# Transformer block: layer norm, state-space branch, softmax attention, top-2 gated experts

A Trainium2 kernel in raw Bass, and a series of changes to it. Each change is traced through the code, then its result is given.

The kernel handles eight batches of 512 tokens by 256 features; a plan table sorted by step number fills five instruction queues, one per engine, before anything is emitted. The fp32 operands of most matmuls are split into high and low parts; results that go through `bank` alternate over the two PSUM banks `FB`, while `SB`, `TB` and `OB` serve the attention scores, their transposed form and the value sums. The state-space kernel is built once by `krylov` and `response`, and `bias_tile` folds its step response `SR` into `Bt`, which the convolution of every batch reads. `SR` and `V0` are views of `th`, which later holds the Tanh result. Ordering comes from `Marks`: an instruction with a `tell` raises its queue's semaphore by 1, a DMA raises the semaphore passed to it by 16, and `emit` places a wait on the highest count needed per semaphore.

## The inputs

The reference program's inputs, by name, type and shape:

~~~text
L0_attn_x: float32 [8, 512, 256]
L0_attn_W_in: float32 [256, 512]
L0_attn_b_in: float32 [512]
L0_attn_conv_w: float32 [512, 1, 4]
L0_attn_conv_b: float32 [512]
L0_attn_A: float32 [16, 16]
L0_attn_Bp: float32 [16]
L0_attn_Cp: float32 [16]
L0_attn_Dp: float32 [1]
L0_attn_W_out: float32 [512, 256]
L0_attn_b_out: float32 [256]
L0_ffn_W_qkv: float32 [256, 768]
L0_ffn_b_qkv: float32 [768]
L0_ffn_W_gate: float32 [256, 8]
L0_ffn_b_gate: float32 [8]
L0_ffn_W_experts: float32 [8, 256, 256]
L0_ffn_b_experts: float32 [8, 256]
~~~

## The kernel

This version passes the check below.

~~~python
from contextlib import ExitStack
import concourse.bass as bass
from concourse import mybir
F32 = mybir.dt.float32
F32R = mybir.dt.float32r
ALU = mybir.AluOpType
ACT = mybir.ActivationFunctionType
AX = mybir.AxisListType
NB = 8
S = 512
D = 256
NG = 4 * NB
NI = 16 * NG
ST_LAG = 21
PV_LAG = ST_LAG + 3
NP = 6
NE = 8
class Marks:
    def __init__(self):
        self.at = {}
    def name(self, key, sem, value):
        assert key not in self.at, key
        self.at[key] = (sem, value)
class Queue:
    def __init__(self, marks, sem):
        self.marks, self.sem, self.count, self.ops = marks, sem, 0, []
    def do(self, fn, needs=(), tell=None):
        if tell is not None:
            self.count += 1
            self.marks.name(tell, self.sem, self.count)
        self.ops.append((fn, list(needs), self.sem if tell is not None else None, 1))
    def dma(self, fn, needs, tell, sem, counts):
        counts[sem.name] = counts.get(sem.name, 0) + 16
        self.marks.name(tell, sem, counts[sem.name])
        self.ops.append((fn, list(needs), sem, 16))
    def emit(self, eng):
        seen = {}
        for fn, needs, sem, inc in self.ops:
            most = {}
            for key in needs:
                s, v = self.marks.at[key]
                if v > most.get(s.name, (s, 0))[1]:
                    most[s.name] = (s, v)
            for s, v in most.values():
                if seen.get(s.name, 0) < v:
                    eng.wait_ge(s, v)
                    seen[s.name] = v
            ins = fn(eng)
            if sem is not None:
                ins.then_inc(sem, inc)
def program(nc, x, wqk, bqk, wvg, bv, bg, win, bin_, cw, cb, A, AT, Bp, Cp, Dp, wout, bout, wexp, bexp, out, kd, rd):
    ctx = ExitStack()
    with ctx:
        def sb(name, shape, dt=F32):
            return ctx.enter_context(nc.sbuf_tensor(name, shape, dt))
        def sem(name):
            return ctx.enter_context(nc.semaphore(name))
        PS = [ctx.enter_context(nc.psum_tensor(f"PS{i}", [128, 512], F32)) for i in range(8)]
        SB, TB, OB, FB = PS[0:2], PS[2:4], PS[4:6], PS[6:8]
        qst = sb("qst", [98, 3, 4, 512], F32R)
        kst = sb("kst", [98, 3, 4, 512], F32R)
        Pt = sb("Pt", [128, NP, 512])
        qkh = sb("qkh", [128, 2, 512], F32R)
        qkl = sb("qkl", [128, 2, 512], F32R)
        wqkh = sb("wqkh", [128, 2, 512], F32R)
        wqkl = sb("wqkl", [128, 2, 512], F32R)
        wvh = sb("wvh", [128, 2, 264], F32R)
        wvl = sb("wvl", [128, 2, 264], F32R)
        winh = sb("winh", [128, 2, 512], F32R)
        winl = sb("winl", [128, 2, 512], F32R)
        wouth = sb("wouth", [128, 4, 256], F32R)
        woutl = sb("woutl", [128, 4, 256], F32R)
        weh = sb("weh", [128, 2, 2048], F32R)
        wel = sb("wel", [128, 2, 2048], F32R)
        Rh = sb("Rh", [128, 640], F32R)
        Rl = sb("Rl", [128, 640], F32R)
        Bt = sb("Bt", [128, 4, 512])
        V = sb("V", [128, 2, 4, 16, 17])
        acc = sb("acc", [128, 3, 4, 256])
        xTh = sb("xTh", [128, 2, 512], F32R)
        xTl = sb("xTl", [128, 2, 512], F32R)
        xn = sb("xn", [128, 4, 256])
        xh = sb("xh", [128, 1024], F32R)
        xl = sb("xl", [128, 1024], F32R)
        yh = sb("yh", [128, 2, 512], F32R)
        yl = sb("yl", [128, 2, 512], F32R)
        ys = sb("ys", [128, 2, 512])
        th = sb("th", [128, 512])
        ot = sb("ot", [128, 512])
        ident = sb("ident", [128, 128])
        bvb = sb("bvb", [128, 256])
        boutb = sb("boutb", [128, 256])
        bgb = sb("bgb", [128, 8])
        be = sb("be", [8, 256])
        cpad = sb("cpad", [128, 4, 8])
        cT = sb("cT", [8, 512])
        wr = sb("wr", [128, 8])
        mx = sb("mx", [128, 2, 16])
        mh = sb("mh", [16, 128], F32R)
        ml = sb("ml", [16, 128], F32R)
        st6 = sb("st6", [128, 4, 6])
        mv = sb("mv", [128, 4, 2])
        rs = sb("rs", [128, 4])
        ve = sb("ve", [128, 4])
        mhalf = sb("mhalf", [128, 4])
        rc = sb("rc", [128, 16])
        at = sb("at", [128, 256])
        bq = sb("bq", [128, 4])
        binc = sb("binc", [128, 4])
        cwc = sb("cwc", [128, 4, 4])
        cbc = sb("cbc", [128, 4])
        bw = sb("bw", [128, 4, 4])
        G = sb("G", [128, 10, 4, 8])
        g4 = sb("g4", [128, 6, 4])
        am = sb("am", [16, 2, 16])
        Pm = sb("Pm", [16, 2, 32])
        cpc = sb("cpc", [16, 1])
        V0 = th[0:16, :]
        kp = ys[0:1, :, :].rearrange("p a c -> p (a c)")[:, 0:768]
        dpc = sb("dpc", [1, 1])
        xhn = xh[:, :].rearrange("p (a c) -> p a c", a=4)
        xln = xl[:, :].rearrange("p (a c) -> p a c", a=4)
        zh = xh[:, :].rearrange("p (a c) -> p a c", a=2)
        zl = xl[:, :].rearrange("p (a c) -> p a c", a=2)
        Rraw = ys[:, :, :].rearrange("p a c -> p (a c)")[:, 0:640]
        onesf = ot[:, 0:128]
        marks = Marks()
        counts = {}
        PE, DV, AC, PO, SP = (Queue(marks, sem(f"s_{n}")) for n in ("pe", "dve", "act", "pool", "sp"))
        s_w = [sem(f"s_w{i}") for i in range(8)]
        s_c = [sem(f"s_c{i}") for i in range(13)]
        s_x = [sem(f"s_x{i}") for i in range(3)]
        s_st = [sem(f"s_st{i}") for i in range(3)]
        s_m = [sem(f"s_m{i}") for i in range(3)]
        s_k = sem("s_k")
        s_o = sem("s_o")
        def F(ap):
            return ap.bitcast(F32)
        def dma(q, dst, src, needs, tell, s):
            q.dma(lambda e: e.dma_start(dst, src), needs, tell, s, counts)
        def load_x(b, q=SP):
            dma(q, acc[:, b % 3, :, :], x[b].rearrange("(a p) d -> p a d", p=128),
                [("store", b - 3)] if b >= 3 else [[], [("wl", "we2")], [("wl", "out")]][b], ("x", b), s_x[b % 3])
        def kp_rows(w):
            return w.rearrange("(k p) n -> p k n", p=128)
        stages = [
            ("qk", Pt[:, 0:2, :], wqk, wqkh, wqkl, 1.0),
            ("vg", Pt[:, 2:4, :].rearrange("p a c -> p (a c)")[:, 0:528].rearrange("p (k n) -> p k n", k=2),
             wvg, wvh, wvl, 1.0),
            ("we0", Bt[:, 0:2, :], wexp[:, 0:512], weh[:, :, 0:512], wel[:, :, 0:512], 1.0),
            ("we1", Bt[:, 2:4, :], wexp[:, 512:1024], weh[:, :, 512:1024], wel[:, :, 512:1024], 1.0),
            ("in", Pt[:, 4:6, :], win, winh, winl, 1.0),
            ("out", acc[:, 2, :, :], wout, wouth, woutl, 0.5),
            ("we2", acc[:, 1, :, :].rearrange("p a c -> p (a c)").rearrange("p (k n) -> p k n", k=2),
             wexp[:, 1024:1536], weh[:, :, 1024:1536], wel[:, :, 1024:1536], 1.0),
            ("we3", xn[:, :, :].rearrange("p a c -> p (a c)").rearrange("p (k n) -> p k n", k=2),
             wexp[:, 1536:2048], weh[:, :, 1536:2048], wel[:, :, 1536:2048], 1.0),
        ]
        load_x(0)
        small = [
            (am[:, 0, :], A), (am[:, 1, :], AT), (V0[:, 0:1], Bp.rearrange("(p o) -> p o", o=1)),
            (cpc[:, :], Cp.rearrange("(p o) -> p o", o=1)), (dpc[:, :], Dp.rearrange("(p o) -> p o", o=1)),
            (bq[:, :], bqk), (bvb[:, :], bv), (bgb[:, :], bg),
            (binc[:, :], bin_), (cwc[:, :, :], cw), (cbc[:, :], cb), (boutb[:, :], bout),
        ]
        names = ["A", "AT", "Bp", "Cp", "Dp", "bq", "bv", "bg", "bin", "cw", "cb", "bout"]
        for n, (dst, src) in enumerate(small[:5]):
            dma(PO, dst, src, [], ("c", names[n]), s_c[n])
        for n, (key, stg, src, hi, lo, sc) in enumerate(stages[:7]):
            dma(SP if n % 2 == 0 else AC, stg, kp_rows(src), [], ("w", key), s_w[n])
            if n == 1:
                for i in (5, 6, 7):
                    dma(SP, small[i][0], small[i][1], [], ("c", names[i]), s_c[i])
        for i in range(8, 12):
            dma(SP, small[i][0], small[i][1], [], ("c", names[i]), s_c[i])
        dma(SP, be[:, :], bexp, [], ("c", "be"), s_c[12])
        PO.do(lambda e: e.memset(mhalf[:, :], -0.5), [], ("mhalf",))
        PO.do(lambda e: e.memset(ident[:, :], 0.0), [], ("id0",))
        PO.do(lambda e: e.affine_select(out=ident[:, :], in_=ident[:, :], compare_op=ALU.not_equal, fill=1.0,
                                        base=0, pattern=[[-1, 128]], channel_multiplier=1),
              [("id0",)], ("ident",))
        for k in range(8):
            PO.do(lambda e, k=k: e.memset(wr[:, k:k + 1], float(8 - k)), [], ("wr",) if k == 7 else None)
        PO.do(lambda e: e.memset(kp, 0.0), [], ("kp0",))
        PO.do(lambda e: e.memset(onesf, 1.0), [], ("ones",))
        PO.do(lambda e: e.memset(F(qst[64:96, :, :, :]), 0.0), [("ones",)], ("qpad",))
        PO.do(lambda e: e.memset(F(kst[64:96, :, :, :]), 0.0), [("qpad",)], ("kpad",))
        PO.do(lambda e: e.memset(F(kst[96:98, :, :, :]), -1.0), [("kpad",)], ("kneg",))
        PO.do(lambda e: e.memset(V[:, :, :, :, 16:17], 1.0), [("kneg",)], ("vone",))
        for i in range(2):
            DV.do(lambda e, i=i: e.memset(OB[i][:, :], 0.0), [], ("oz", i))
        def split(n, eng):
            key, stg, src, hi, lo, sc = stages[n]
            AC.do(lambda e: e.activation(hi[:, :, :] if key[0:2] != "we" else hi, stg, ACT.Copy, scale=sc),
                  [("w", key)], ("wh", key))
            h = hi[:, :, :] if key[0:2] != "we" else hi
            lw = lo[:, :, :] if key[0:2] != "we" else lo
            if sc != 1.0:
                for a in range(4):
                    eng.do(lambda e, a=a: e.scalar_tensor_tensor(out=lw[:, a, :], in0=stg[:, a, :], scalar=sc,
                                                                 in1=F(h)[:, a, :], op0=ALU.mult,
                                                                 op1=ALU.subtract),
                           [("wh", key)], ("wl", key) if a == 3 else None)
            else:
                eng.do(lambda e: e.tensor_tensor(lw, stg, F(h), ALU.subtract), [("wh", key)], ("wl", key))
        def ln_stats(b, a):
            xa = acc[:, b % 3, a, :]
            DV.do(lambda e: e.bn_stats(st6[:, a, :], xa), [("x", b)], ("bn", b, a))
            DV.do(lambda e: e.bn_aggr(mv[:, a, :], st6[:, a, :]),
                  [("bn", b, a)] + ([("xn", b - 1, a)] if b else []), ("ag", b, a))
            if a == 3:
                DV.do(lambda e: e.tensor_scalar(ve[:, :], mv[:, :, 1], 1e-5, None, ALU.add),
                      [("ag", b, i) for i in range(4)], ("ve", b))
                PO.do(lambda e: e.tensor_tensor(rs[:, :], ve[:, :], mhalf[:, :], ALU.pow),
                      [("ve", b), ("mhalf",)], ("rs", b))
        def ln_norm(b, a):
            xa = acc[:, b % 3, a, :]
            DV.do(lambda e: e.tensor_scalar(xn[:, a, :], xa, mv[:, a, 0:1], rs[:, a:a + 1],
                                            ALU.subtract, ALU.mult),
                  [("rs", b)] + ([("xl", b - 1, a), ("T", b - 1, 1)] if b else []), ("xn", b, a))
            free = [("Y", b - 1, 3)] if b else []
            PO.do(lambda e: e.tensor_copy(xhn[:, a, :], xn[:, a, :]), [("xn", b, a)] + free, ("xh", b, a))
            PO.do(lambda e: e.tensor_tensor(xln[:, a, :], xn[:, a, :], F(xhn[:, a, :]), ALU.subtract),
                  [("xh", b, a)], ("xl", b, a))
            PO.do(lambda e: e.tensor_tensor(xa, xa, boutb[:, :], ALU.add), [("xn", b, a), ("c", "bout")],
                  ("ax", b, a))
        fill = {"n": 0, "read": [[], []]}
        def bank():
            i = fill["n"] % 2
            fill["n"] += 1
            needs, fill["read"][i] = fill["read"][i], []
            return i, FB[i], needs
        def three(P, pairs, tell, needs, start=True, stop=True):
            n = 3 * len(pairs)
            k = 0
            for (lh, ll), (rh, rl) in pairs:
                for u, v in ((lh, rh), (ll, rh), (lh, rl)):
                    PE.do(lambda e, u=u, v=v, k=k: e.matmul(P, u, v, start=(start and k == 0),
                                                            stop=(stop and k == n - 1)),
                          needs if k == 0 else [], tell if k == n - 1 else None)
                    k += 1
        def unit_T(b, f):
            i, P, needs = bank()
            for a in range(4):
                PE.do(lambda e, a=a: e.transpose(P[:, 128 * a:128 * a + 128], xn[:, a, 128 * f:128 * f + 128],
                                                 ident[:, :]),
                      needs + [("xn", b, a), ("ident",)], ("T", b, f) if a == 3 else None)
            free = [("M", b - 1, 15), ("QK", b - 1, 1, 1)] if b else []
            AC.do(lambda e: e.copy(xTh[:, f, :], P[:, :]), [("T", b, f)] + free, ("xTh", b, f))
            DV.do(lambda e: e.tensor_tensor(xTl[:, f, :], P[:, :], F(xTh[:, f, :]), ALU.subtract),
                  [("xTh", b, f)], ("xTl", b, f))
            fill["read"][i] = [("xTl", b, f)]
        def xT_ready(b):
            return [("xTh", b, 0), ("xTh", b, 1), ("xTl", b, 0), ("xTl", b, 1)]
        def unit_V(b, a):
            i, P, needs = bank()
            ts = slice(128 * a, 128 * a + 128)
            three(P[:, 0:264], [((xTh[:, f, ts], xTl[:, f, ts]), (wvh[:, f, :], wvl[:, f, :])) for f in range(2)],
                  ("V", b, a), needs + xT_ready(b) + [("wh", "vg"), ("wl", "vg")])
            DV.do(lambda e: e.tensor_tensor(V[:, b % 2, a, :, 0:16],
                                            P[:, 0:256].rearrange("p (h d) -> p h d", h=16),
                                            bvb[:, :].rearrange("p (h d) -> p h d", h=16), ALU.add),
                  [("V", b, a), ("c", "bv")] + ([("PV", 64 * (b - 2) + 63)] if b >= 2 else []), ("Vs", b, a))
            DV.do(lambda e: e.tensor_tensor(G[:, 0, a, :], P[:, 256:264], bgb[:, :], ALU.add),
                  [("V", b, a), ("c", "bg")] + ([("g", b - 1, "c")] if b else []), ("lg", b, a))
            fill["read"][i] = [("Vs", b, a), ("lg", b, a)]
            if a == 3:
                gate(b)
        def gate(b):
            def bc(v):
                return v.unsqueeze(2).to_broadcast([128, 4, 8])
            def step(key, fn, needs):
                DV.do(fn, [("g", b, k) for k in needs], ("g", b, key))
            DV.do(lambda e: e.tensor_reduce(g4[:, 0, :], G[:, 0, :, :], AX.X, ALU.max),
                  [("lg", b, a) for a in range(4)], ("g", b, "m"))
            step("s", lambda e: e.tensor_tensor(G[:, 1, :, :], G[:, 0, :, :], bc(g4[:, 0, :]), ALU.subtract), ["m"])
            AC.do(lambda e: e.activation(G[:, 2, :, :], G[:, 1, :, :], ACT.Exp), [("g", b, "s")], ("g", b, "e"))
            step("z", lambda e: e.tensor_reduce(g4[:, 1, :], G[:, 2, :, :], AX.X, ALU.add), ["e"])
            step("r", lambda e: e.reciprocal(g4[:, 2, :], g4[:, 1, :]), ["z"])
            step("g", lambda e: e.tensor_tensor(G[:, 3, :, :], G[:, 2, :, :], bc(g4[:, 2, :]), ALU.mult), ["r"])
            src, val = 3, "g"
            wrb = wr[:, :].unsqueeze(1).to_broadcast([128, 4, 8])
            for r in range(2):
                step(f"x{r}", lambda e, src=src: e.tensor_reduce(g4[:, 3, :], G[:, src, :, :], AX.X, ALU.max),
                     [val] if r == 0 else [val, "q0"])
                step(f"q{r}", lambda e, src=src: e.tensor_tensor(G[:, 4, :, :], G[:, src, :, :],
                                                                 bc(g4[:, 3, :]), ALU.is_ge),
                     [f"x{r}"] + (["k0"] if r else []))
                DV.do(lambda e: e.tensor_tensor(G[:, 5, :, :], G[:, 4, :, :], wrb, ALU.mult),
                      [("g", b, f"q{r}"), ("wr",)], ("g", b, f"w{r}"))
                step(f"y{r}", lambda e: e.tensor_reduce(g4[:, 4, :], G[:, 5, :, :], AX.X, ALU.max), [f"w{r}"])
                step(f"k{r}", lambda e, r=r: e.tensor_tensor(G[:, 6 + r, :, :], G[:, 5, :, :], bc(g4[:, 4, :]),
                                                             ALU.is_equal), [f"y{r}"])
                if r == 0:
                    step("d", lambda e: e.scalar_tensor_tensor(out=G[:, 8, :, :], in0=G[:, 6, :, :], scalar=-2.0,
                                                               in1=G[:, 3, :, :], op0=ALU.mult, op1=ALU.add),
                         ["k0"])
                    src, val = 8, "d"
            step("t", lambda e: e.tensor_tensor(G[:, 9, :, :], G[:, 6, :, :], G[:, 7, :, :], ALU.add), ["k1"])
            free = [("M", b - 1, 15), ("g", b - 1, "u"), ("Ms", b - 1, 15)] if b else []
            DV.do(lambda e: e.tensor_tensor(cpad[:, :, :], G[:, 3, :, :], G[:, 9, :, :], ALU.mult),
                  [("g", b, "t")] + free, ("g", b, "c"))
        def unit_C(b):
            i, P, needs = bank()
            for a in range(4):
                PE.do(lambda e, a=a: e.transpose(P[0:8, 128 * a:128 * a + 128], cpad[:, a, :], ident[:, :]),
                      needs + [("g", b, "c"), ("ident",)] if a == 0 else [], ("g", b, "u") if a == 3 else None)
            DV.do(lambda e: e.tensor_copy(cT[:, :], P[0:8, :]),
                  [("g", b, "u")] + ([("O", b - 1, 0, 1)] if b else []), ("cT", b))
            fill["read"][i] = [("cT", b)]
        def unit_QK(b, half, w):
            i, P, needs = bank()
            m = 2 * w + half
            cs = slice(128 * m, 128 * m + 128)
            three(P[:, :], [((wqkh[:, f, cs], wqkl[:, f, cs]), (xTh[:, f, :], xTl[:, f, :])) for f in range(2)],
                  ("QK", b, half, w), needs + xT_ready(b) + [("wh", "qk"), ("wl", "qk")])
            g = 4 * b + 2 * half
            free = [("st", g - 1, k) for k in range(8)] if g else []
            AC.do(lambda e: e.activation(qkh[:, w, :], P[:, :], ACT.Identity, bias=bq[:, m:m + 1]),
                  [("QK", b, half, w), ("c", "bq")] + free, ("qkh", b, half, w))
            DV.do(lambda e: e.scalar_tensor_tensor(out=qkl[:, w, :], in0=P[:, :], scalar=bq[:, m:m + 1],
                                                   in1=F(qkh[:, w, :]), op0=ALU.add, op1=ALU.subtract),
                  [("qkh", b, half, w), ("c", "bq")] + free, ("qkl", b, half, w))
            fill["read"][i] = [("qkl", b, half, w)]
        def unit_Z(b, f):
            i, P, needs = bank()
            fs = slice(128 * f, 128 * f + 128)
            k = 0
            for c, (lo, n, r) in enumerate(((0, 512, 128), (128, 384, 128), (256, 256, 128), (256, 256, 0))):
                for u, v in ((xhn, Rh), (xln, Rh), (xhn, Rl)):
                    PE.do(lambda e, c=c, lo=lo, n=n, r=r, u=u, v=v, k=k: e.matmul(
                        P[:, lo:lo + n], u[:, c, fs], v[:, r:r + n], start=(k == 0), stop=(k == 11)),
                        needs + [("xh", b, 3), ("xl", b, 3), ("Rh",), ("Rl",)] if k == 0 else [],
                        ("Z", b, f) if k == 11 else None)
                    k += 1
            fill["read"][i] = [("zl", b, f)]
            if f == 1:
                for g in range(2):
                    j = (i + 1 + g) % 2
                    Q = FB[j]
                    AC.do(lambda e, g=g, Q=Q: e.copy(zh[:, g, :], Q[:, :]), [("Z", b, 0), ("Z", b, 1)],
                          ("zh", b, g))
                    DV.do(lambda e, g=g, Q=Q: e.tensor_tensor(zl[:, g, :], Q[:, :], F(zh[:, g, :]), ALU.subtract),
                          [("zh", b, g)], ("zl", b, g))
        def unit_Y(b, d):
            i, P, needs = bank()
            ds = slice(128 * d, 128 * d + 128)
            three(P[:, :], [((winh[:, f, ds], winl[:, f, ds]), (zh[:, f, :], zl[:, f, :])) for f in range(2)],
                  ("Y", b, d), needs + [("zh", b, 0), ("zh", b, 1), ("zl", b, 0), ("zl", b, 1),
                                        ("wh", "in"), ("wl", "in")])
            y = ys[:, d % 2, :]
            prev = ("y", b, d - 2) if d >= 2 else (("y", b - 1, d + 2) if b else ("s_ready",))
            DV.do(lambda e: e.scalar_tensor_tensor(out=y, in0=P[:, :], scalar=cwc[:, d, 3:4], in1=Bt[:, d, :],
                                                   op0=ALU.mult, op1=ALU.add),
                  [("Y", b, d), ("B", d), prev, ("c", "cw")], ("v", b, d, 0))
            for s in (1, 2, 3):
                DV.do(lambda e, s=s: e.scalar_tensor_tensor(out=y[:, s:512], in0=P[:, 0:512 - s],
                                                            scalar=cwc[:, d, 3 - s:4 - s], in1=y[:, s:512],
                                                            op0=ALU.mult, op1=ALU.add),
                      [("v", b, d, s - 1)], ("v", b, d, s))
            fill["read"][i] = [("v", b, d, 3)]
            n = 4 * b + d
            last = ("yl", n - 1) if n else None
            AC.do(lambda e: e.activation(th[:, :], y, ACT.Tanh, scale=0.5),
                  [("v", b, d, 3)] + ([last, ("yh", n - 1)] if last else [("B", k) for k in range(4)]), ("th", b, d))
            DV.do(lambda e: e.scalar_tensor_tensor(out=th[:, :], in0=th[:, :], scalar=1.0, in1=y,
                                                   op0=ALU.add, op1=ALU.mult), [("th", b, d)], ("y", b, d))
            hb, half = d % 2, d // 2
            free = []
            if half == 1:
                free = [("O", b, 0, 0), ("O", b, 0, 1)]
            elif b:
                free = [("O", b - 1, 1, 0), ("O", b - 1, 1, 1)]
            AC.do(lambda e: e.copy(yh[:, hb, :], th[:, :]), [("y", b, d)] + free, ("yh", n))
            PO.do(lambda e: e.tensor_tensor(yl[:, hb, :], th[:, :], F(yh[:, hb, :]), ALU.subtract),
                  [("yh", n)] + free, ("yl", n))
        def bias_tile(d):
            sr = SR
            DV.do(lambda e: e.tensor_scalar(bw[:, d, :], cwc[:, d, :], binc[:, d:d + 1], None, ALU.mult),
                  [("c", "cw"), ("c", "bin")], ("bw", d))
            DV.do(lambda e: e.tensor_scalar(Bt[:, d, :], sr, cbc[:, d:d + 1], None, ALU.mult),
                  [("sr",), ("c", "cb"), ("wl", "we0"), ("wl", "we1")], ("B", d, -1))
            for s in range(4):
                DV.do(lambda e, s=s: e.scalar_tensor_tensor(out=Bt[:, d, s:512], in0=sr[:, 0:512 - s],
                                                            scalar=bw[:, d, 3 - s:4 - s], in1=Bt[:, d, s:512],
                                                            op0=ALU.mult, op1=ALU.add),
                      [("bw", d), ("B", d, s - 1)], ("B", d, s) if s < 3 else ("B", d))
        def unit_O(b, half, a2):
            i, P, needs = bank()
            ready = [("yh", 4 * b + 2 * half + k) for k in range(2)] + [("yl", 4 * b + 2 * half + k) for k in range(2)]
            ready += [("wh", "out"), ("wl", "out")]
            for a in (2 * a2, 2 * a2 + 1):
                o = P[:, 256 * (a % 2):256 * (a % 2) + 256]
                ts = slice(128 * a, 128 * a + 128)
                if half == 0:
                    PE.do(lambda e, a=a, o=o: e.matmul(o, cT[:, 128 * a:128 * a + 128], be[:, :],
                                                       start=True, stop=False),
                          needs + [("cT", b), ("c", "be")])
                three(o, [((yh[:, k, ts], yl[:, k, ts]), (wouth[:, 2 * half + k, :], woutl[:, 2 * half + k, :]))
                          for k in range(2)],
                      ("O", b, half, a2) if a % 2 else None, needs + ready, start=(half == 1))
            v = acc[:, b % 3, 2 * a2:2 * a2 + 2, :].rearrange("p a c -> p (a c)")
            DV.do(lambda e: e.tensor_tensor(v, P[:, :], v, ALU.add),
                  [("O", b, half, a2)] + grown(b, 2 * a2) + grown(b, 2 * a2 + 1), ("Os", b, half, a2))
            last[(b, 2 * a2)] = last[(b, 2 * a2 + 1)] = ("Os", b, half, a2)
            fill["read"][i] = [("Os", b, half, a2)]
        last = {}
        def grown(b, a):
            return [last.get((b, a), ("ax", b, a))]
        def unit_M(b, n):
            i, P, needs = bank()
            a, e2 = n // 4, n % 4
            ts = slice(128 * a, 128 * a + 128)
            es = slice(512 * e2, 512 * e2 + 512)
            three(P[:, :], [((xTh[:, f, ts], xTl[:, f, ts]), (weh[:, f, es], wel[:, f, es])) for f in range(2)],
                  ("M", b, n), needs + xT_ready(b) + [("wh", f"we{e2}"), ("wl", f"we{e2}")])
            v = acc[:, b % 3, a, :]
            for k in range(2):
                tell = ("Ms", b, n) if k else ("Ms0", b, n)
                DV.do(lambda e, k=k: e.scalar_tensor_tensor(out=v, in0=P[:, 256 * k:256 * k + 256],
                                                            scalar=cpad[:, a, 2 * e2 + k:2 * e2 + k + 1], in1=v,
                                                            op0=ALU.mult, op1=ALU.add),
                      [("M", b, n), ("g", b, "c")] + grown(b, a), tell)
                last[(b, a)] = tell
            fill["read"][i] = [("Ms", b, n)]
        for k in range(2):
            AC.do(lambda e, k=k: e.activation(Pm[:, 0, 16 * k:16 * k + 16], am[:, k, :], ACT.Tanh),
                  [("c", "A"), ("c", "AT")], ("pm", 0) if k else None)
        def krylov(s):
            i, P, needs = bank()
            m = 1 << s
            pw = Pm[:, s % 2, 0:16]
            pt = Pm[:, s % 2, 16:32]
            need = needs + [("pm", s), ("kv", s - 1) if s else ("c", "Bp")]
            PE.do(lambda e: e.matmul(P[0:16, 0:m], pt, V0[:, 0:m], start=True, stop=True), need,
                  ("kx", s) if s == 8 else None)
            if s < 8:
                PE.do(lambda e: e.matmul(P[0:16, 256:272], pt, pw, start=True, stop=True))
                PE.do(lambda e: e.matmul(P[0:16, 272:288], pw, pt, start=True, stop=True), [], ("kx", s))
                DV.do(lambda e: e.tensor_copy(Pm[:, (s + 1) % 2, :], P[0:16, 256:288]), [("kx", s)],
                      ("pm", s + 1))
            DV.do(lambda e: e.tensor_copy(V0[:, m:2 * m], P[0:16, 0:m]), [("kx", s)], ("kv", s))
            fill["read"][i] = [("kv", s)] + ([("pm", s + 1)] if s < 8 else [])
        def response():
            i, P, needs = bank()
            PE.do(lambda e: e.matmul(P[0:1, :], cpc[:, :], V0[:, :], start=True, stop=True),
                  needs + [("kv", 8), ("c", "Cp")], ("kr",))
            DV.do(lambda e: e.tensor_copy(kp[:, 256:768], P[0:1, :]), [("kr",), ("kp0",)], ("kp1",))
            DV.do(lambda e: e.tensor_tensor(kp[:, 256:257], kp[:, 256:257], dpc[:, :], ALU.add),
                  [("kp1",), ("c", "Dp")], ("kp",))
            fill["read"][i] = [("kp1",)]
            dma(SP, kd[:, 0:768], kp, [("kp",)], ("kd",), s_k)
            dma(SP, bass.AP(rd.tensor, 0, [[897, 128], [1, 767]]), bass.AP(kd.tensor, 1, [[0, 128], [1, 767]]),
                [("kd",)], ("rd",), s_k)
            dma(SP, Rraw, rd[:, 127:767], [("rd",)], ("Rraw",), s_k)
            AC.do(lambda e: e.copy(Rh[:, :], Rraw), [("Rraw",)], ("Rh",))
            DV.do(lambda e: e.tensor_tensor(Rl[:, :], Rraw, F(Rh[:, :]), ALU.subtract), [("Rh",)], ("Rl",))
        SR = th[:, :]
        def steps():
            i, P, needs = bank()
            for c, (lo, n, r) in enumerate(((0, 512, 128), (128, 384, 128), (256, 256, 128), (384, 128, 128))):
                PE.do(lambda e, lo=lo, n=n, r=r, c=c: e.matmul(P[:, lo:lo + n], onesf, Rraw[:, r:r + n],
                                                               start=(c == 0), stop=(c == 3)),
                      needs + [("Rraw",), ("ones",)] if c == 0 else [], ("ss",) if c == 3 else None)
            DV.do(lambda e: e.tensor_copy(SR, P[:, :]), [("ss",), ("Rl",)], ("sr",))
            fill["read"][i] = [("sr",)]
            marks.at[("s_ready",)] = marks.at[("sr",)]
        def stack(g):
            r, p = g % 3, 64 * (g % 2)
            b, half = g // 4, (g % 4) // 2
            need = [("qkh", b, half, 0), ("qkh", b, half, 1), ("qkl", b, half, 0), ("qkl", b, half, 1)]
            if g >= 3:
                need += [("ST", 16 * (g - 3) + 15)]
            parts = [(qst, 0, qkh, 0), (qst, 1, qkh, 0), (qst, 2, qkl, 0), (qst, 3, qkl, 0),
                     (kst, 0, qkh, 1), (kst, 1, qkl, 1), (kst, 2, qkh, 1), (kst, 3, qkl, 1)]
            for k, (dst, row, src, w) in enumerate(parts):
                dma(SP, F(dst[16 * row:16 * row + 16, r, :, :]), F(src[p:p + 64, w, :]), need, ("st", g, k), s_st[r])
        def scores(n):
            g, j, a = n // 16, n % 16 // 4, n % 4
            r = g % 3
            P = SB[n % 2]
            need = [("mx", n - 2)] if n >= 2 else []
            if n % 16 == 0:
                need += [("st", g, k) for k in range(8)] + [("qpad",), ("kpad",)]
            PE.do(lambda e: e.matmul(P[:, :], qst[0:96, r, j, 128 * a:128 * a + 128], kst[0:96, r, j, :],
                                     start=True, stop=True), need, ("S", n))
            DV.do(lambda e: e.tensor_reduce(mx[:, g % 2, n % 16:n % 16 + 1], P[:, :], AX.X, ALU.max),
                  [("S", n)] + ([("mt", g - 2)] if g >= 2 and n % 16 == 0 else []), ("mx", n))
        def maxima(g):
            i, P, needs = bank()
            PE.do(lambda e: e.transpose(P[0:16, 0:128], mx[:, g % 2, :], ident[:, :]),
                  needs + [("mx", 16 * g + 15), ("ident",)], ("mt", g))
            free = [("mr", g - 1, 0), ("mr", g - 1, 1)] if g else []
            DV.do(lambda e: e.tensor_copy(mh[:, :], P[0:16, 0:128]), [("mt", g)] + free, ("mh", g))
            DV.do(lambda e: e.tensor_tensor(ml[:, :], P[0:16, 0:128], F(mh[:, :]), ALU.subtract), [("mh", g)],
                  ("ml", g))
            fill["read"][i] = [("ml", g)]
            for k, m in enumerate((mh, ml)):
                dma(SP, F(qst[96 + k:97 + k, g % 3, :, :]), F(m[:, :]), [("ml", g)]
                    + ([("ST", 16 * (g - 3) + 15)] if g >= 3 else []), ("mr", g, k), s_m[g % 3])
        def turned(n):
            g, a, j = n // 16, n % 16 // 4, n % 4
            r = g % 3
            P = TB[n % 2]
            need = [("ex", n - 2)] if n >= 2 else []
            if n % 16 == 0:
                need += [("mr", g, 0), ("mr", g, 1), ("kneg",)]
            PE.do(lambda e: e.matmul(P[:, :], kst[0:98, r, j, 128 * a:128 * a + 128], qst[0:98, r, j, :],
                                     start=True, stop=True), need, ("ST", n))
            AC.do(lambda e: e.activation(Pt[:, n % NP, :], P[:, :], ACT.Exp, scale=0.25),
                  [("ST", n)] + ([("PV", n - NP)] if n >= NP else [("wl", "qk"), ("wl", "vg"), ("wl", "in")]),
                  ("ex", n))
        def values(n):
            g, a, j = n // 16, n % 16 // 4, n % 4
            b, h = g // 4, 4 * (g % 4) + j
            O = OB[g % 2]
            need = [("ex", n)]
            if n % 16 == 0:
                need += [("Vs", b, 3), ("vone",), ("oz", g % 2)] + ([("oc", g - 2)] if g >= 2 else [])
            PE.do(lambda e: e.matmul(O[32 * j:32 * j + 17, :], V[:, b % 2, a, h, :], Pt[:, n % NP, :],
                                     start=(a == 0), stop=(a == 3)), need, ("PV", n))
        def outputs_a(g):
            AC.do(lambda e: e.copy(ot[:, :], OB[g % 2][:, :]),
                  [("PV", 16 * g + 15)] + ([("ox", g - 1)] if g else [("ss",)]), ("oc", g))
        def outputs_b(g):
            b = g // 4
            i, P, needs = bank()
            for a in range(4):
                PE.do(lambda e, a=a: e.transpose(P[:, 128 * a:128 * a + 128], ot[:, 128 * a:128 * a + 128],
                                                 ident[:, :]),
                      needs + [("oc", g)] if a == 0 else [], ("ox", g) if a == 3 else None)
            O4 = P[:, :].rearrange("p (a c) -> p a c", c=32)
            DV.do(lambda e: e.reciprocal(rc[:, :].unsqueeze(2), O4[:, :, 16:17]),
                  [("ox", g)] + ([("an", g - 1)] if g else []), ("rc", g))
            DV.do(lambda e: e.tensor_tensor(at[:, :].rearrange("p (a c) -> p a c", c=16), O4[:, :, 0:16],
                                            rc[:, :].unsqueeze(2).to_broadcast([128, 16, 16]), ALU.mult),
                  [("rc", g)] + ([("ad", g - 1)] if g else []), ("an", g))
            fill["read"][i] = [("an", g)]
            c = 64 * (g % 4)
            v = acc[:, b % 3, :, c:c + 64]
            PO.do(lambda e: e.tensor_tensor(v, v, at[:, :].rearrange("p (a c) -> p a c", a=4), ALU.add),
                  [("an", g)] + [k for a in range(4) for k in grown(b, a)], ("ad", g))
            if g % 4 == 3:
                dma(SP, out[b].rearrange("(a p) d -> p a d", p=128), acc[:, b % 3, :, :],
                    [("ad", g - k) for k in range(4)], ("store", b), s_o)
        plan = {}
        def put(s, order, fn, *args):
            plan.setdefault(s, []).append((order, len(plan[s]) if s in plan else 0, fn, args))
        def units(b, table):
            for s, fn, *args in table:
                put(64 * b + s, 5, fn, b, *args)
        common = [(10, unit_QK, 1, 0), (14, unit_QK, 1, 1), (18, unit_M, 7), (19, unit_M, 8), (21, unit_M, 9),
                  (22, unit_M, 10), (24, unit_M, 11), (25, unit_M, 12), (27, unit_M, 13), (28, unit_M, 14),
                  (30, unit_M, 15)]
        usual = [(-32, unit_T, 0), (-31, unit_T, 1), (-29, unit_Z, 0), (-28, unit_Z, 1), (-25, unit_V, 0),
                 (-24, unit_V, 1), (-23, unit_V, 2), (-22, unit_V, 3), (-21, unit_QK, 0, 0), (-19, unit_QK, 0, 1),
                 (-17, unit_Y, 0), (-15, unit_C), (-14, unit_Y, 1), (-12, unit_M, 0), (-10, unit_M, 1),
                 (-8, unit_M, 2), (-6, unit_O, 0, 0), (-4, unit_O, 0, 1), (-3, unit_M, 3), (-1, unit_Y, 2),
                 (1, unit_M, 4), (3, unit_Y, 3), (5, unit_M, 5), (7, unit_M, 6), (12, unit_O, 1, 0),
                 (16, unit_O, 1, 1)] + common
        first = [(-32, unit_T, 0), (-31, unit_T, 1), (-25, unit_V, 0), (-26, unit_QK, 0, 0), (-27, unit_QK, 0, 1),
                 (-24, unit_V, 1), (-23, unit_V, 2), (-22, unit_V, 3), (2, unit_C), (1, unit_M, 0), (3, unit_M, 1),
                 (4, unit_M, 2), (5, unit_Z, 0), (6, unit_Z, 1), (7, unit_M, 3), (8, unit_Y, 0), (9, unit_M, 4),
                 (11, unit_Y, 1), (13, unit_M, 5), (15, unit_M, 6), (16, unit_O, 0, 0), (17, unit_O, 0, 1),
                 (17, unit_Y, 2), (20, unit_Y, 3), (23, unit_O, 1, 0), (25, unit_O, 1, 1)] + common
        units(0, first)
        for b in range(1, NB):
            units(b, usual)
        for b in range(1, NB):
            put(64 * b - 70 if b > 1 else -10, 0, load_x, b)
            for a in range(4):
                put(64 * b - 46 + a, 6, ln_stats, b, a)
                put(64 * b - 42 + 2 * a, 6, ln_norm, b, a)
        for a in range(4):
            put(-40, 1, ln_stats, 0, a)
        for a in range(4):
            put(-39, 1, ln_norm, 0, a)
        put(-39, 2, split, 0, DV)
        put(-39, 2, split, 1, DV)
        def we3():
            key, stg, src, hi, lo, sc = stages[7]
            dma(SP, stg, kp_rows(src), [("T", 0, 1), ("xl", 0, 3)], ("w", key), s_w[7])
        put(-30, 9, we3)
        for k, n in enumerate((2, 3, 4, 5, 6, 7)):
            put(-20 + k, 3, split, n, DV if n in (5,) else PO)
        for s in range(9):
            put(-33 + s if s < 2 else -33 + s, 7, krylov, s)
        put(-22, 7, response)
        put(-1, 7, steps)
        for d in range(4):
            put(4 + d, 6, bias_tile, d)
        for g in range(NG):
            put(max(16 * g - 11, -11) if g > 1 else (-11 if g == 0 else 0), 1, stack, g)
            put(16 * g + 17, 4, maxima, g)
            put(16 * g + 15 + PV_LAG + 1, 3, outputs_a, g)
            put(16 * g + 15 + PV_LAG + 2, 4, outputs_b, g)
        for n in range(NI):
            put(n, 2, scores, n)
            put(n + ST_LAG, 2, turned, n)
            put(n + PV_LAG, 2, values, n)
        for s in sorted(plan):
            for order, k, fn, args in sorted(plan[s], key=lambda t: t[:2]):
                fn(*args)
        SP.do(lambda e: e.nop(), [("store", NB - 1)])
        block = ctx.enter_context(nc.Block())
        @block.tensor
        def _(e):
            PE.emit(e)
        @block.vector
        def _(e):
            DV.emit(e)
        @block.scalar
        def _(e):
            AC.emit(e)
        @block.gpsimd
        def _(e):
            PO.emit(e)
        @block.sync
        def _(e):
            SP.emit(e)
def kernel(**inputs):
    import numpy as _np
    import concourse.bacc as _bacc
    from concourse import mybir as _mybir
    from concourse.bass_utils import run_bass_kernel_spmd as _run
    t = {k: _np.ascontiguousarray(v) for k, v in inputs.items()}
    def heads(w):
        s = w.shape[:-1]
        return w.reshape(*s, -1, 4, 16).swapaxes(-1, -2).reshape(*s, -1)
    wqkv, bqkv = t["L0_ffn_W_qkv"], t["L0_ffn_b_qkv"]
    lay = {
        "x": t["L0_attn_x"],
        "wqk": heads(wqkv[:, 0:512]),
        "bqk": heads(bqkv[0:512]).reshape(4, 128).T,
        "wvg": _np.concatenate([wqkv[:, 512:768], t["L0_ffn_W_gate"]], axis=1),
        "bv": _np.broadcast_to(bqkv[512:768], (128, 256)),
        "bg": _np.broadcast_to(t["L0_ffn_b_gate"], (128, 8)),
        "win": t["L0_attn_W_in"],
        "bin": t["L0_attn_b_in"].reshape(4, 128).T,
        "cw": t["L0_attn_conv_w"].reshape(4, 128, 4).transpose(1, 0, 2),
        "cb": t["L0_attn_conv_b"].reshape(4, 128).T,
        "A": t["L0_attn_A"],
        "AT": t["L0_attn_A"].T,
        "Bp": t["L0_attn_Bp"],
        "Cp": t["L0_attn_Cp"],
        "Dp": t["L0_attn_Dp"],
        "wout": t["L0_attn_W_out"],
        "bout": _np.broadcast_to(t["L0_attn_b_out"], (128, 256)),
        "wexp": t["L0_ffn_W_experts"].transpose(1, 0, 2).reshape(256, 2048),
        "bexp": t["L0_ffn_b_experts"],
    }
    nc = _bacc.Bacc("TRN2", target_bir_lowering=False, num_devices=1)
    arrays, args = {}, []
    for name, a in lay.items():
        a = _np.ascontiguousarray(a)
        arrays[f"in_{name}"] = a
        args.append(nc.dram_tensor(f"in_{name}", a.shape, _mybir.dt.from_np(a.dtype), kind="ExternalInput").ap())
    o = nc.dram_tensor("out_0", (8, 512, 256), _mybir.dt.float32, kind="ExternalOutput").ap()
    kd = nc.dram_tensor("kd", (1, 768), _mybir.dt.float32, kind="Internal").ap()
    rd = nc.dram_tensor("rd", (128, 896), _mybir.dt.float32, kind="Internal").ap()
    program(nc, *args, o, kd, rd)
    r = _run(nc, [arrays], core_ids=[0])
    return r.results[0]["out_0"]
~~~

## The check

Each version is built for the chip and then run in the instruction-level simulator with its race detector on. The run must end, and the outputs must be finite and agree with the reference within bounds. A version can fail by a data race (a PSUM bank conflict among them), a semaphore race, a deadlock, NaN or inf, wrong values, a read of memory that it has not written, or a refusal by the build. The simulator fills memory that was never written with NaN and refuses most reads of bytes that still belong to an earlier tile.

## Change 1, to the kernel above

~~~diff
--- before.py
+++ after.py
@@ -348,6 +348,8 @@
             three(P[:, :], [((winh[:, f, ds], winl[:, f, ds]), (zh[:, f, :], zl[:, f, :])) for f in range(2)],
                   ("Y", b, d), needs + [("zh", b, 0), ("zh", b, 1), ("zl", b, 0), ("zl", b, 1),
                                         ("wh", "in"), ("wl", "in")])
+            if b == 0:
+                bias_tile(d)
             y = ys[:, d % 2, :]
             prev = ("y", b, d - 2) if d >= 2 else (("y", b - 1, d + 2) if b else ("s_ready",))
             DV.do(lambda e: e.scalar_tensor_tensor(out=y, in0=P[:, :], scalar=cwc[:, d, 3:4], in1=Bt[:, d, :],
@@ -362,7 +364,7 @@
             n = 4 * b + d
             last = ("yl", n - 1) if n else None
             AC.do(lambda e: e.activation(th[:, :], y, ACT.Tanh, scale=0.5),
-                  [("v", b, d, 3)] + ([last, ("yh", n - 1)] if last else [("B", k) for k in range(4)]), ("th", b, d))
+                  [("v", b, d, 3)] + ([last, ("yh", n - 1)] if last else []), ("th", b, d))
             DV.do(lambda e: e.scalar_tensor_tensor(out=th[:, :], in0=th[:, :], scalar=1.0, in1=y,
                                                    op0=ALU.add, op1=ALU.mult), [("th", b, d)], ("y", b, d))
             hb, half = d % 2, d // 2
@@ -587,8 +589,6 @@
             put(-33 + s if s < 2 else -33 + s, 7, krylov, s)
         put(-22, 7, response)
         put(-1, 7, steps)
-        for d in range(4):
-            put(4 + d, 6, bias_tile, d)
         for g in range(NG):
             put(max(16 * g - 11, -11) if g > 1 else (-11 if g == 0 else 0), 1, stack, g)
             put(16 * g + 17, 4, maxima, g)
~~~

The four bias_tile calls move from the plan table into unit_Y for b == 0, one per d, and the first Tanh no longer waits for the ("B", k) marks. Two things are to be checked: whether Bt[:, d, :] is complete when the first convolution step of unit_Y reads it, and whether th still holds the step response SR at every bias_tile read, given the Tanh writes to th.

`bias_tile(d)` queues six Vector instructions: one for `bw`, then five that write `Bt[:, d, :]`, the last telling `("B", d)`. The first convolution step stands behind them on the same queue and lists `("B", d)` among its needs, so `emit` places a wait on that count. `Bt[:, d, :]` is complete when `in1=Bt[:, d, :]` is read.

`SR` is `th[:, :]`, filled by `steps`. In `unit_Y(0, 0)`, at step 8, the five reads of `SR` come before `("v", 0, 0, 3)`, so block 0 is right. The Tanh then writes `th`, and the Vector instruction that tells `("y", 0, 0)` waits for `("th", 0, 0)` and writes `th` again. `unit_Y(0, 1)` is planned at step 11, so `bias_tile(1)` stands behind that wait and reads (tanh + 1) times y of block 0.

Blocks 2 and 3 read the products of blocks 1 and 2 in the same way. The accesses are ordered, so nothing races, but three of the four blocks of `Bt` hold wrong data. `bias_tile` runs only for `b == 0`, so all eight batches get wrong values.

Verdict: it gives wrong values.

Result: the version gave wrong values.

~~~text
output 0 (8, 512, 256): relative error 5.205e-02 (under 2e-2 is asked for); farthest at (1, 13, 145): -1.6420221328735352 for -1.3817623853683472
~~~

## Change 2, to the kernel above

~~~diff
--- before.py
+++ after.py
@@ -183,7 +183,8 @@
             PO.do(lambda e, k=k: e.memset(wr[:, k:k + 1], float(8 - k)), [], ("wr",) if k == 7 else None)
         PO.do(lambda e: e.memset(kp, 0.0), [], ("kp0",))
         PO.do(lambda e: e.memset(onesf, 1.0), [], ("ones",))
-        PO.do(lambda e: e.memset(F(qst[64:96, :, :, :]), 0.0), [("ones",)], ("qpad",))
+        PO.do(lambda e: e.memset(cpad[:, :, :], 0.0), [], ("cpad0",))
+        PO.do(lambda e: e.memset(F(qst[64:96, :, :, :]), 0.0), [("cpad0",)], ("qpad",))
         PO.do(lambda e: e.memset(F(kst[64:96, :, :, :]), 0.0), [("qpad",)], ("kpad",))
         PO.do(lambda e: e.memset(F(kst[96:98, :, :, :]), -1.0), [("kpad",)], ("kneg",))
         PO.do(lambda e: e.memset(V[:, :, :, :, 16:17], 1.0), [("kneg",)], ("vone",))
~~~

A Pool memset of cpad to zero is added after the one of onesf, and the qst padding memset now waits for it instead of for ("ones",). Two things are to be checked: whether the memset of cpad has finished before the Vector write of cpad in gate(0), and whether the wait on ("cpad0",) still places the qst padding memset after the fill of onesf.

On the Pool queue the marks count `mhalf` 1, `id0` 2, `ident` 3, `wr` 4, `kp0` 5, `ones` 6, `cpad0` 7 and `qpad` 8. The `qst` memset is issued only after `s_pool` reaches 7, and just seven increments are queued before it, so the `cpad` memset is complete before count 8 exists. `kpad`, `kneg` and `vone` bring the count to 11, and the `pow` of `ln_stats(0, 3)` tells `("rs", 0)` at 12. `ln_norm(0, 0)`, at step -39, makes the Vector queue wait for that 12. `gate(0)` is called from `unit_V(0, 3)` at step -22, behind that wait, so its write of `cpad` follows the memset.

The fill of `onesf` tells count 6 and the new memset tells 7. A wait for 7 needs all seven increments, `ones` included, so the `qst` memset still follows the fill. `onesf` is `ot[:, 0:128]`, which shares no bytes with `qst`, and `steps` names `("ones",)` itself. The `cpad` memset has empty needs, so the Pool queue's wait on its own semaphore is always met.

Verdict: it passes the check.

Result: the version passed the check.

## Change 3, to the kernel above

~~~diff
--- before.py
+++ after.py
@@ -348,6 +348,8 @@
             three(P[:, :], [((winh[:, f, ds], winl[:, f, ds]), (zh[:, f, :], zl[:, f, :])) for f in range(2)],
                   ("Y", b, d), needs + [("zh", b, 0), ("zh", b, 1), ("zl", b, 0), ("zl", b, 1),
                                         ("wh", "in"), ("wl", "in")])
+            if b == 0:
+                bias_tile(d)
             y = ys[:, d % 2, :]
             prev = ("y", b, d - 2) if d >= 2 else (("y", b - 1, d + 2) if b else ("s_ready",))
             DV.do(lambda e: e.scalar_tensor_tensor(out=y, in0=P[:, :], scalar=cwc[:, d, 3:4], in1=Bt[:, d, :],
@@ -587,8 +589,6 @@
             put(-33 + s if s < 2 else -33 + s, 7, krylov, s)
         put(-22, 7, response)
         put(-1, 7, steps)
-        for d in range(4):
-            put(4 + d, 6, bias_tile, d)
         for g in range(NG):
             put(max(16 * g - 11, -11) if g > 1 else (-11 if g == 0 else 0), 1, stack, g)
             put(16 * g + 17, 4, maxima, g)
~~~

The four bias_tile calls move from the plan table into unit_Y for b == 0, one per d, while the first Tanh keeps its waits on all four ("B", k) marks. Two things are to be checked: whether ("B", 3) can be reached on s_dve before the Vector queue waits for ("th", 0, 0), and whether th holds SR until the last bias_tile has read it.

In plan order, `bias_tile(0)` inside `unit_Y(0, 0)` takes counts 90 to 95 of `s_dve`, and the four convolution steps take 96 to 99. The next Vector instruction tells `("y", 0, 0)` and needs `("th", 0, 0)`. `bias_tile(3)` is now queued by `unit_Y(0, 3)` at step 20, where `("B", 3)` is count 160. The Tanh that tells `("th", 0, 0)` needs all four `("B", k)`, and `emit` keeps the highest, so the ACT queue waits for `s_dve` at 160.

The circle closes there. The Vector queue stands at 99 until the Tanh is done; the Tanh stands until 160; the 61 missing increments all come from the parked Vector instruction and those behind it. `("B", 3)` cannot be reached before that wait.

`th` is written next by that same Tanh, which cannot start before 160. `SR` therefore stays intact for `bias_tile(1)` to `bias_tile(3)`, but those calls are never reached. The Tensor queue stops too, since `scores(11)` needs `("mx", 9)`, which the Vector queue holds behind the blocked instruction, and the kernel never ends.

Verdict: it deadlocks.

Result: the version deadlocked.

~~~text
DeadlockException: Deadlock detected!
simulate(): machine quiescent with 49 timeline(s) still parked — deadlock:
  core 0 I-10009: parked on SemWait { wait: SyncWait { sync_type: semaphore, id: 101, ant_name: Some("s_dve"), wait_mode: sem_ge_imm, wait_value: Some(131), wait_reg: None }, receive_overhead_ns: 0 }
  core 0 I-263: parked on DeviceAcquire { device: Engine { engine: PE, component: WAIT_STAGE }, role: OTHER, parts: DeviceParts { mask: 65535, mode: 0 } }
  core 0 I-263: parked on SemWait { wait: SyncWait { sync_type: semaphore, id: 101, ant_name: Some("s_dve"), wait_mode: sem_ge_imm, wait_value: Some(101), wait_reg: None }, receive_overhead_ns: 29 }
  core 0 I-265: parked on DeviceAcquire { device: Engine { engine: PE, component: WAIT_STAGE }, role: OTHER, parts: DeviceParts { mask: 65535, mode: 0 } }
[cut]
~~~

## Change 4, to the kernel above

~~~diff
--- before.py
+++ after.py
@@ -362,7 +362,7 @@
             n = 4 * b + d
             last = ("yl", n - 1) if n else None
             AC.do(lambda e: e.activation(th[:, :], y, ACT.Tanh, scale=0.5),
-                  [("v", b, d, 3)] + ([last, ("yh", n - 1)] if last else [("B", k) for k in range(4)]), ("th", b, d))
+                  [("v", b, d, 3)] + ([last, ("yh", n - 1)] if last else []), ("th", b, d))
             DV.do(lambda e: e.scalar_tensor_tensor(out=th[:, :], in0=th[:, :], scalar=1.0, in1=y,
                                                    op0=ALU.add, op1=ALU.mult), [("th", b, d)], ("y", b, d))
             hb, half = d % 2, d // 2
~~~

The first Tanh of unit_Y no longer waits for the four ("B", k) marks and keeps only its wait on ("v", 0, 0, 3). Two things are to be checked: whether reaching ("v", 0, 0, 3) on s_dve implies that all four bias_tile calls have finished reading SR in th, and whether every matmul that reads V0, the same bytes, is complete before that Tanh writes.

The plan puts `bias_tile(d)` at steps 4 to 7 and `unit_Y(0, 0)` at step 8. On `s_dve` the last instruction of `bias_tile(3)` is count 112, and the four convolution steps are 114 to 117. The step telling `("v", 0, 0, 3)` needs `("v", 0, 0, 2)`, so the Vector queue first waits for 116. Only 116 increments are queued ahead of that wait, so every instruction that raises one of them is complete, all reads of `SR` included. Count 117 therefore implies the four `bias_tile` calls.

`V0` is `th[0:16, :]`. Its last reader is the matmul of `response`, which tells `("kr",)`. From there `kp1`, `kp`, `kd`, `rd`, `Rraw`, `Rh` and `Rl` each wait for the one before, and the copy into `SR` needs `("Rl",)`. That copy is count 69, below 117. The `krylov` matmuls come before `("kr",)` through `("kv", 8)` and each `("kx", s)`; the Trainium skill's page "TensorE: Matmul & The Clock Gate" states that matmuls complete in program order. The Tanh writes bytes that no pending instruction reads.

Verdict: it passes the check.

Result: the version passed the check.
